# A change to a kernel

A Trainium2 kernel in raw Bass. Each change is traced through the code before it is run; then its result is given, and at the end why.

## The inputs

From the reference program:

~~~python
kernel_name = 'mk_adj_resnorm_d2_adj_r2_2e3fe5'
~~~

The reference program's inputs, by name, type and shape:

~~~text
x: float32 [5120, 64]
adj: float32 [5120, 5120]
L0_gnn_W_u: float32 [64, 64]
L0_gnn_diag_u: float32 [2048]
L0_gnn_par_u: float32 [2]
L0_gnn_W_i: float32 [64, 64]
L0_gnn_diag_i: float32 [3072]
L0_gnn_par_i: float32 [2]
L0_gnn_ln_gamma: float32 [64]
L0_gnn_ln_beta: float32 [64]
L1_gnn_weights: float32 [4, 64, 64]
L1_gnn_bias: float32 [64]
~~~

## The kernel

This version passes the check below. Parts that the changes do not touch are left out, as marked.

~~~python
import numpy as np
import concourse.bass as bass
import concourse.mybir as mybir
from concourse.alu_op_type import AluOpType as ALU
F32 = mybir.dt.float32
ACT = mybir.ActivationFunctionType
N, D = 5120, 64
USERS = 2048
P = 128
BLK = 512
SUB = BLK // P
NB = N // BLK
TILES = N // P
FUSED = 4
PLAIN = NB - FUSED
RING = NB
EPS = 1e-5
LO, HI = slice(0, D), slice(D, 2 * D)
# ... lines 19 to 23 left out
def row_blocks(s, i):
    if s == 0 and i < PLAIN:
        return ([("single", j, LO, -1) for j in range(i, PLAIN)]
                + [("pair", j, None, unit_of(0, j)) for j in range(i)])
    if s == 0:
        return [("pair", j, None, unit_of(0, j)) for j in range(PLAIN)]
    if s == 1:
        return ([("single", j, HI, unit_of(0, j)) for j in range(min(PLAIN, i), i + 1)]
                + [("pair", j, None, unit_of(1, j)) for j in range(NB - 1, i, -1)])
    if s == 2:
        return ([("single", i, LO, unit_of(1, i))]
                + [("pair", j, None, unit_of(2, j)) for j in range(i)])
    js = list(range(NB - 1, i - 1, -1))
    if i == NB - 2:
        js.reverse()
    return [("single", j, HI, unit_of(2, j)) for j in js]
AHEAD = {NB: [(NB, 0), (NB, 1), (NB, 2), (NB + 1, 0), (NB + 1, 1), (NB + 1, 2)],
         2 * NB: [(2 * NB + 1, 0), (2 * NB + 2, 0)],
         3 * NB: [(3 * NB + 1, 0)]}
EARLY = [block for blocks in AHEAD.values() for block in blocks]
def sweep_order():
    for u in range(UNITS):
        row = row_blocks(*row_of(u))
        own = [m for m in range(len(row)) if (u, m) not in EARLY]
        work = [("block", *block) for block in AHEAD.get(u, [])]
        at_once = not work and row[own[0]][3] == u - 1
        work += [("block", u, m) for m in own]
        work.insert(0 if at_once else 1, ("turn", u, 0))
        yield from work
def has(kind, u):
    return any(b[0] == kind for b in row_blocks(*row_of(u)))
def stays(j):
    return j == NB - 1
def dve_sums(u):
    return row_of(u) != (3, 0)
def act_sums(u):
    s, i = row_of(u)
    return s > 0 or i >= PLAIN
def act_saves(u):
    return row_of(u)[0] < 3 and has("pair", u)
def upto(flag, u):
    return sum(flag(v) for v in range(u + 1))
def both(u):
    return has("single", u) and has("pair", u)
def projection(u):
    return u - NB
def projections_in(u):
    if u == 2 * NB:
# ... lines 72 to 82 stand in the diff
class Steps:
    def __init__(self, eng, sem):
        self.eng, self.sem, self.base, self.n = eng, sem, 0, 0
    def link(self, ins):
        self.n += 1
        ins.then_inc(self.sem, 1)
        self.eng.wait_ge(self.sem, self.base + self.n)
def build(nc, a_nat, a_tr, x, xT, diag, rows, weights, out):
    from contextlib import ExitStack
    ctx = ExitStack()
    with ctx:
        def sb(name, shape):
            return ctx.enter_context(nc.sbuf_tensor(name, shape, F32))
        def sem(name):
            return ctx.enter_context(nc.semaphore(name))
        ring = sb("ring", [P, RING, SUB, BLK])
        kept = sb("kept", [P, NB, SUB, BLK])
        ops = sb("ops", [P, TILES, 2 * D])
        acc = sb("acc", [P, TILES, D])
        save = sb("save", [P, NB, BLK])
        sums = sb("sums", [P, 2, BLK])
        tmp = sb("tmp", [P, SUB, D])
        work = sb("work", [P, SUB, D])
        pfused = sb("pfused", [P, SUB, D])
        result = pfused
        feat = sb("feat", [P, BLK])
        ident = sb("ident", [P, P])
        w_pair = sb("w_pair", [P, 2 * D])
        w_z = sb("w_z", [P, 2 * D])
        w_w = sb("w_w", [P, 2 * D])
        rows_sb = sb("rows_sb", [P, 3 * D + 4])
        gamma_sb, beta_sb, bias_sb = (rows_sb[:, n * D:(n + 1) * D] for n in range(3))
        par_sb = rows_sb[:, 3 * D:]
        diag_sb, coef = sb("diag_sb", [P, TILES]), sb("coef", [P, 2])
# ... lines 117 to 130 stand in the diff
        inputs_in = sem("inputs_in")
        weights_ready = sem("weights_ready")
# ... lines 133 to 143 stand in the diff
        h_done = sem("h_done")
        h_saved = sem("h_saved")
        blocks_used = sem("blocks_used")
        singles_done = sem("singles_done")
        row_done = sem("row_done")
        sum_a, sum_d = sem("sum_a"), sem("sum_d")
        saved = sem("saved")
        row_turned = sem("row_turned")
        row_ready = sem("row_ready")
        pair_turned = sem("pair_turned")
        feat_ready = sem("feat_ready")
        proj_done = sem("proj_done")
        proj_used = sem("proj_used")
        var_ready, rstd_ready = sem("var_ready"), sem("rstd_ready")
        dve_step = sem("dve_step")
        result_ready = sem("result_ready")
        stored = sem("stored")
        block = ctx.enter_context(nc.Block())
        INPUTS = 3
# ... lines 163 to 204 stand in the diff
            for n, part in enumerate(PARTS):
                nodes = slice(part.start * P, part.stop * P)
                sp.dma_start(xT_sb[:, nodes], xT[:, nodes]).then_inc(xT_in[n], 16)
                sp.dma_start(acc_half[:, :, part], x_half[:, :, part]).then_inc(x_in[n], 16)
# ... lines 209 to 221 stand in the diff
                i, row = row_of(u)[1], row_blocks(*row_of(u))
                j = row[m][1]
# ... lines 224 to 234 stand in the diff
                    gone.append((singles_done, upto(both, u)))
                else:
                    counted += 1
# ... lines 238 to 245 stand in the diff
            def transposes(into, src):
                for a in range(SUB):
                    ins = nc.tensor.transpose(bank[into][:, a * P:(a + 1) * P], src(a), ident[:, :])
                return ins
            pe.wait_ge(inputs_in, 16 * INPUTS)
# ... lines 251 to 274 stand in the diff
                    pe.wait_ge(slice_kept, SUB * (turned_before(q, b) + 1))
# ... lines 276 to 327 stand in the diff
                    pe.wait_ge(row_ready, u + 1)
# ... lines 329 to 335 stand in the diff
                if upto(act_sums, v):
                    pe.wait_ge(sum_a, upto(act_sums, v))
                if v < 2 * NB:
                    ins = transposes(into, lambda a: sums[:, v % 2, a * P:(a + 1) * P])
                else:
                    if v == 2 * NB:
                        pe.wait_ge(weights_ready, 1)
                    for a in range(SUB):
                        ins = nc.tensor.matmul(bank[into][:, a * P:(a + 1) * P],
                                               sums[:, v % 2, a * P:(a + 1) * P],
                                               (w_z if v < 3 * NB else w_w)[:, :], start=True, stop=True)
                ins.then_inc(row_turned, 1)
            def project_turn(v):
                w, i = projection(v), row_of(v)[1]
                need_row(v)
# ... lines 351 to 357 stand in the diff
                if w == 0:
                    pe.wait_ge(weights_ready, 1)
                pe.wait_ge(feat_ready, w + 1)
# ... lines 361 to 367 stand in the diff
                ins.then_inc(proj_done, 1)
            begun, project_now = set(), []
            for what, u, m in sweep_order():
                s, i = row_of(u)
                row = row_blocks(s, i)
                if what == "turn":
                    turn_last(u)
                    project_now = projections_in(u)
                    for v in project_now[:-1]:
                        project_turn(v)
                        project(v)
                    if project_now:
                        project_turn(project_now[-1])
                    continue
                kind, j, half, need = row[m]
                singles = [m for m, b in enumerate(row) if b[0] == "single"]
                pairs = [m for m, b in enumerate(row) if b[0] == "pair"]
                if u not in begun:
# ... lines 386 to 402 stand in the diff
                    pe.wait_ge(col_ready, COLS + 1 - min(LEFT[-1] - j, 2))
# ... lines 404 to 411 stand in the diff
                    ins = single(single_bank_of(u), lambda a: ops[:, SUB * j + a, half], block_of,
                                 m == singles[0], m == singles[-1])
                else:
                    for a in range(SUB):
                        ins = nc.tensor.matmul(bank[PAIR_BANK + u % 2][:, :], ops[:, SUB * j + a, :],
                                               block_of(a), start=m == pairs[0] and a == 0,
                                               stop=m == pairs[-1] and a == SUB - 1)
                if m == len(row) - 1:
                    ins.then_inc(row_done, 1)
                elif both(u) and m == singles[-1]:
# ... lines 422 to 429 stand in the diff
            turn_last(UNITS)
        @block.scalar
# ... lines 432 to 458 stand in the diff
                    act.wait_ge(pair_turned, w + 1)
                    if w:
                        act.wait_ge(proj_done, w)
                    copy(feat[:, :], bank[TURN_BANK][:, :]).then_inc(feat_ready, 1)
            def store(v):
                i = row_of(v)[1]
                act.wait_ge(result_ready, v - 3 * NB + 1)
                act.dma_start(out[:, SUB * i:SUB * (i + 1), :], result[:, :, :]).then_inc(stored, 16)
            for u in range(UNITS):
                s, i = row_of(u)
                feats(u)
                if u >= 3 * NB + 2:
                    store(u - 2)
                if both(u):
                    act.wait_ge(singles_done, upto(both, u))
                else:
                    act.wait_ge(row_done, u + 1)
                if u < 2:
                    act.wait_ge(col_turned, COLS)
                else:
                    act.wait_ge(row_turned, u - 1)
                single_bank, pair_bank = bank[single_bank_of(u)], bank[PAIR_BANK + u % 2]
# ... lines 481 to 487 stand in the diff
                    elif s == 2:
                        ins = copy(into[HI], single_bank[HI, :])
                    elif i:
                        ins = copy(into[LO], single_bank[LO, :])
                    else:
                        ins = copy(into, single_bank[:, :])
                    ins.then_inc(sum_a, 1)
                if act_saves(u):
                    act.wait_ge(row_done, u + 1)
                    act.wait_ge(sum_d, upto(dve_sums, u))
                    if upto(act_sums, u):
                        act.wait_ge(sum_a, upto(act_sums, u))
                    half = LO if s == 1 else HI
                    copy(save[half, i, :], pair_bank[half, :]).then_inc(saved, 1)
            store(UNITS - 2)
            store(UNITS - 1)
            act.wait_ge(stored, 16 * NB)
        @block.vector
        def _(dve):
            steps = Steps(dve, dve_step)
            link = steps.link
            add = lambda to, a, b: nc.vector.tensor_tensor(to, a, b, ALU.add)
            mul = lambda to, a, b: nc.vector.tensor_tensor(to, a, b, ALU.mult)
            def over_rows(v, n=SUB):
                return v.unsqueeze(1).to_broadcast([P, n, D])
            dve.wait_ge(inputs_in, 16 * INPUTS)
            mul(coef[:, 0:1], par_sb[:, 0:1], par_sb[:, 1:2])
            link(mul(coef[:, 1:2], par_sb[:, 2:3], par_sb[:, 3:4]))
            for n, part in enumerate((diag_sb[:, 0:USERS // P], diag_sb[:, USERS // P:])):
                ins = nc.vector.tensor_scalar(part, part, coef[:, n:n + 1], None, ALU.mult)
            link(ins)
            for g in range(GROUPS):
                if g * SUB in (PARTS[0].start, PARTS[1].start):
                    dve.wait_ge(x_in[g > 0], 16)
                dve.wait_ge(xw_done, g + 1)
# ... lines 523 to 530 stand in the diff
            nc.vector.scalar_tensor_tensor(acc[:, :, :], acc[:, :, :], 2.0, over_rows(beta_sb, TILES),
                                           ALU.mult, ALU.add).then_inc(col_ready, 1)
            dve.wait_ge(const_step, 3)
            for half in (LO, HI):
                nc.vector.tensor_tensor(w_pair[:, half], w10_in, w32_in, ALU.subtract)
                nc.vector.tensor_scalar(w_w[:, half], w33_in, 2.0, None, ALU.mult)
            nc.vector.tensor_scalar(w_z[:, HI], w22_in, 2.0, None, ALU.mult)
            add(w_z[:, LO], ident[:, LO], ident[:, HI]).then_inc(weights_ready, 1)
# ... lines 539 to 582 stand in the diff
            done, per = steps.n, LANES
            with dve.Fori(1, FUSED) as q:
                steps.base, steps.n = done + per * (q - 1), 0
                turn(q, False)
# ... lines 587 to 598 stand in the diff
                norms += 1
                for a in range(SUB):
                    ins = nc.vector.bn_stats(stats[:, a, :], src[:, a, :])
                link(ins)
                for a in range(SUB):
                    ins = nc.vector.bn_aggr(mv[:, a, :], stats[:, a, :])
                link(ins)
                nc.vector.tensor_scalar(veps[:, :], mv[:, :, 1], EPS, None, ALU.add).then_inc(var_ready, 1)
                dve.wait_ge(rstd_ready, norms)
                for a in range(SUB):
                    ins = nc.vector.tensor_scalar(to[:, a, :], src[:, a, :], mv[:, a, 0:1], rstd[:, a:a + 1],
                                                  ALU.subtract, ALU.mult)
                return ins
            def use_projection(v):
                w, i = projection(v), row_of(v)[1]
                rows = slice(SUB * i, SUB * (i + 1))
                dve.wait_ge(proj_done, w + 1)
                link(add(acc[:, rows, :], halves(PROJ_BANK)[0], over_rows(bias_sb)))
                add(acc[:, rows, :], acc[:, rows, :], ops[:, rows, HI]).then_inc(proj_used, 1)
                dve.wait_ge(proj_used, w + 1)
# ... lines 619 to 624 stand in the diff
                    dve.wait_ge(row_done, u + 1)
                if u < 2:
                    dve.wait_ge(col_turned, COLS)
                else:
                    dve.wait_ge(row_turned, u - 1)
                single_bank, pair_bank = bank[single_bank_of(u)], bank[PAIR_BANK + u % 2]
                into = sums[:, u % 2, :]
                if dve_sums(u):
# ... lines 633 to 639 stand in the diff
                        found = (s == 1 and i > 0) or (s == 2 and i < NB - 1) or s == 3
                        first = single_bank[part, :]
                        if found:
                            dve.wait_ge(saved, upto(act_saves, unit_of(s - 1, i)))
                    if found:
                        ins = add(into[part], first, save[part, i, :])
                    else:
                        ins = nc.vector.tensor_copy(into[part], first)
                    if both(u):
                        link(ins)
                        dve.wait_ge(row_done, u + 1)
                        ins = add(into[end], pair_bank[end, :], into[end])
                    ins.then_inc(sum_d, 1)
                dve.wait_ge(row_turned, u + 1)
                low, high = halves(single_bank_of(u))
                t0, sum_of = ops[:, rows, HI], acc[:, rows, :]
                if s < 2:
                    link(nc.vector.tensor_copy(tmp[:, :, :], high))
                if s == 0:
                    v = work[:, :, :]
                    link(add(v, low, tmp[:, :, :]))
                    link(norm(v, v))
                    link(mul(v, v, over_rows(gamma_sb)))
                    link(add(v, v, sum_of))
                    norm(t0, v).then_inc(row_ready, 1)
                elif s == 1:
                    add(ops[:, rows, LO], low, tmp[:, :, :]).then_inc(row_ready, 1)
                elif s == 2:
                    add(sum_of, high, sum_of)
                    nc.vector.scalar_tensor_tensor(t0, low, 2.0, t0, ALU.mult, ALU.subtract
                                                   ).then_inc(row_ready, 1)
                else:
                    add(work[:, :, :], high, sum_of).then_inc(row_ready, 1)
                    if u > 3 * NB:
                        dve.wait_ge(stored, 16 * (u - 3 * NB))
                dve.wait_ge(row_ready, u + 1)
                if s == 3:
                    norm(result, work).then_inc(result_ready, 1)
                    dve.wait_ge(result_ready, u - 3 * NB + 1)
                for v in projections_in(u + 1):
                    use_projection(v)
        @block.gpsimd
        def _(pool):
            nc.gpsimd.memset(minus_half[:, :], -0.5).then_inc(const_step, 1)
            nc.gpsimd.memset(ident[:, :], 0.0).then_inc(const_step, 1)
            pool.wait_ge(const_step, 2)
            nc.gpsimd.affine_select(out=ident[:, :], in_=ident[:, :], compare_op=ALU.not_equal, fill=1.0,
                                    base=0, pattern=[[-1, P]], channel_multiplier=1).then_inc(const_step, 1)
            pool.wait_ge(xw_done, GROUPS)
            for part in (slice(0, NB // 2), slice(NB // 2, NB)):
                nc.gpsimd.memset(save[:, part, :], 0.0).then_inc(h_saved, 1)
            with pool.Fori(0, NORMS) as n:
                pool.wait_ge(var_ready, n + 1)
                nc.gpsimd.tensor_tensor(rstd[:, :], veps[:, :], minus_half[:, :], ALU.pow).then_inc(rstd_ready, 1)
def kernel(x, adj, L0_gnn_W_u, L0_gnn_diag_u, L0_gnn_par_u, L0_gnn_W_i, L0_gnn_diag_i, L0_gnn_par_i,
           L0_gnn_ln_gamma, L0_gnn_ln_beta, L1_gnn_weights, L1_gnn_bias):
    import concourse.bacc as bacc
    from concourse.bass_utils import run_bass_kernel_spmd
# ... lines 698 to 703 stand in the diff
        return lay(v.reshape(-1, P).T)
    arrays = {
        "a_nat": blocks(adj), "a_tr": blocks(adj.T),
        "x": lay(x.reshape(TILES, P, D).transpose(1, 0, 2)), "xT": lay(x.reshape(2, N // 2, D).transpose(0, 2, 1)).reshape(P, N // 2),
# ... lines 708 to 714 stand in the diff
    build(nc, t["a_nat"], t["a_tr"], t["x"], t["xT"], t["diag"], t["rows"], t["weights"], out)
    r = run_bass_kernel_spmd(nc, [arrays], core_ids=[0])
    return lay(r.results[0]["out"].transpose(1, 0, 2)).reshape(N, D)
~~~

## The check

Each version is built for the chip and then run in the instruction-level simulator with its race detector on. The run must end, and the outputs must be finite and agree with the reference within bounds. A version can fail by a data race, a semaphore race, a deadlock, NaN or inf, wrong values, a read of memory that it has not written, or a refusal by the build. The simulator fills memory that was never written with NaN and refuses most reads of bytes that still belong to an earlier tile.

## Change 1, to the kernel above

~~~diff
--- before.py
+++ after.py
@@ -72,11 +72,23 @@
         return [u - 2, u - 1]
     return [u - 2] if NB <= u - 2 < 2 * NB - 2 else []
 LANES = 2
-LEFT = tuple(range(FUSED, PLAIN))
+LEFT = (FUSED, FUSED + 1)
+assert LEFT[-1] == PLAIN - 1
 COLS = NB
-LAST_H = ({2: 0, 4: 1, 6: 2, 8: 3}, {2: 4, 5: 5, 8: 6}, {1: 7, 2: 8, 3: 9})
+LEFTS = NB // 2
+LEFT_SPLIT = (2, 3)
+LEFT_FIRST = ((0, 6, (0, 4)), (0, 7, (0, 4)), (0, 8, (0, 4)), (1, 9, (0, 2)))
+LEFT_LAST = ((0, 9, (0, 4)), (1, 9, (2, 4)))
+OTHERS = NB + LEFTS
+SHIFT = len(LEFT_FIRST) - LEFTS
+LAST_H = ((0, 1), (0, 2), (0, 3), (0, 4), (1, 1), (1, 2), (1, 3), (2, 1), (2, 2), (3, 1))
+assert len(LAST_H) == NB
 ALL_H = FUSED * NB
-ALL_PLAIN = NB * FUSED
+def left_of(k, q):
+    n = 0 if k < LEFT_SPLIT[0] else 1
+    return n, LEFT_SPLIT[n] * (q - 1) + k - n * LEFT_SPLIT[0], (0, SUB)
+def h_before(i):
+    return ZEROED + (FUSED - 1) * NB + i + 1
 def by_pe(b):
     return b % 2 == 1
 ZEROED = 2
@@ -117,14 +129,16 @@
         stats, mv = sb("stats", [P, SUB, 6]), sb("mv", [P, SUB, 2])
         veps, rstd, minus_half = sb("veps", [P, SUB]), sb("rstd", [P, SUB]), sb("minus_half", [P, SUB])
         xT_sb = save[:, 0:NB // 2, :].rearrange("p b c -> p (b c)")
-        w_in = feat[:, 0:6 * D]
-        w_ui, w10_in, w32_in, w22_in, w33_in = (w_in[:, a * D:b * D] for a, b in (
-            (0, 2), (2, 3), (3, 4), (4, 5), (5, 6)))
+        w_in = feat[:, 0:8 * D]
+        w_ui, w_ii, w10_in, w32_in, w22_in, w33_in = (w_in[:, a * D:b * D] for a, b in (
+            (0, 2), (2, 4), (4, 5), (5, 6), (6, 7), (7, 8)))
         bank = [ctx.enter_context(nc.psum_tensor(f"bank{n}", [P, BLK], F32)) for n in range(8)]
         PAIR_BANK, TURN_BANK, PROJ_BANK = 4, 6, 7
-        COL_BANK = 3
+        LEFT_BANK = 2
+        e_feat = feat[:, :].rearrange("p (k a f) -> p k a f", k=2, a=SUB)
+        e_left = (e_feat[:, 0], e_feat[:, 1], work[:, :, :], e_feat[:, 0], e_feat[:, 1])
         def single_bank_of(u):
-            return (u + 2) % 4
+            return u % 4
         loaded = [sem(f"loaded{n}") for n in range(RING)]
         xT_in = [sem(f"xT_in{n}") for n in range(2)]
         x_in = [sem(f"x_in{n}") for n in range(2)]
@@ -133,11 +147,12 @@
         const_step = sem("const_step")
         xw_done = sem("xw_done")
         e_ready = sem("e_ready")
-        plain_used = sem("plain_used")
+        others_used = sem("others_used")
         fused_done = sem("fused_done")
         slice_turned = sem("slice_turned")
         slice_kept = sem("slice_kept")
         block_kept = sem("block_kept")
+        e_placed = sem("e_placed")
         col_out = sem("col_out")
         col_turned = sem("col_turned")
         col_ready = sem("col_ready")
@@ -163,42 +178,62 @@
         NORMS = 3 * NB
         GROUPS = TILES // SUB // 2
         def group_bank(g):
-            return (0, 2, 4, 6, 4)[g]
-        def slot_of(b, lane):
-            return (LANES * b + lane) % RING
-        def loads_of(q, b, lane):
-            return LANES * NB // RING * q + (LANES * b + lane) // RING + 1
-        def plain_count(q, b):
-            return NB * q + b + 1
+            return (4, 5, 6, 7, 3)[g]
+        HALF = RING // 2
+        def fused_slot(b):
+            return b % HALF
+        def fused_loads(q, b):
+            return NB // HALF * q + b // HALF + 1
+        def plain_place(b, first):
+            return b + b // 2 + (0 if first else SHIFT)
+        def left_place(k, first):
+            return 3 * k + 2 + (0 if first else SHIFT)
+        LAST_PLACES = tuple(OTHERS + SHIFT + n for n in range(len(LEFT_LAST)))
+        def other_slot(g):
+            return HALF + g % HALF
+        def other_loads(q, g):
+            return OTHERS // HALF * q + g // HALF + 1
+        def others_count(q, g):
+            return OTHERS * q + g + 1
         def turned_before(q, b):
             return NB // 2 * q + b // 2
         def turned_count(q, lane):
             return LANES * q + lane + 1
+        G = LAST_PLACES[-1] + 1 - HALF
+        FREED = (fused_slot(5), fused_slot(6), fused_slot(7), other_slot(G), other_slot(G + 1),
+                 other_slot(G + 2), fused_slot(9), other_slot(G + 3), other_slot(G + 4), fused_slot(8))
+        assert sorted(FREED) == list(range(RING))
         PARTS = (slice(0, 2 * SUB), slice(2 * SUB, TILES // 2))
         x_half = x.rearrange("p (h t) d -> p h t d", h=2)
         acc_half = acc[:, :, :].rearrange("p (h t) d -> p h t d", h=2)
         @block.sync
         def _(sp):
-            def load(slot, src):
-                sp.dma_start(ring[:, slot], src).then_inc(loaded[slot], 16)
-            def wait_used(q, m):
-                b, lane = m // LANES, m % LANES
-                if lane:
-                    sp.wait_ge(plain_used, plain_count(q, b))
-                elif by_pe(b):
+            def load(slot, src, slices=(0, SUB)):
+                part = slice(*slices)
+                sp.dma_start(ring[:, slot, part], src[:, part]).then_inc(loaded[slot], 16)
+            def block_at(at):
+                return a_nat[bass.ds(at, 1)].rearrange("o p (a c) -> p (o a) c", a=SUB)
+            def wait_fused(q, b):
+                if by_pe(b):
                     sp.wait_ge(slice_turned, SUB * (turned_before(q, b) + 1))
                 else:
                     sp.wait_ge(block_kept, turned_before(q, b) + 1)
+            def load_other(q, g, at, slices=(0, SUB)):
+                if g >= HALF or not isinstance(q, int):
+                    sp.wait_ge(others_used, others_count(q, g - HALF))
+                load(other_slot(g), block_at(at), slices)
             def turn(q, first):
-                for m in range(LANES * NB):
-                    b, lane = m // LANES, m % LANES
-                    col = (q + PLAIN, q)[lane]
-                    if m >= RING:
-                        wait_used(q, m - RING)
+                for b in range(NB):
+                    if b >= HALF:
+                        wait_fused(q, b - HALF)
                     elif not first:
-                        wait_used(q - 1, m + LANES * NB - RING)
-                    load(slot_of(b, lane), a_nat[bass.ds(col * NB + b, 1)].rearrange("o p c -> p (o c)")
-                         .rearrange("p (a c) -> p a c", a=SUB))
+                        wait_fused(q - 1, b + NB - HALF)
+                    load(fused_slot(b), block_at((q + PLAIN) * NB + b))
+                    load_other(q, plain_place(b, first), q * NB + b)
+                    k = b // 2
+                    if b % 2 and not (first and k >= len(LEFT_FIRST)):
+                        n, row, slices = LEFT_FIRST[k] if first else left_of(k, q)
+                        load_other(q, left_place(k, first), LEFT[n] * NB + row, slices)
             sp.dma_start(w_in, weights).then_inc(inputs_in, 16)
             sp.dma_start(diag_sb[:, :], diag).then_inc(inputs_in, 16)
             sp.dma_start(rows_sb[:, :], rows.partition_broadcast(P)).then_inc(inputs_in, 16)
@@ -209,13 +244,8 @@
             turn(0, True)
             with sp.Fori(1, FUSED) as q:
                 turn(q, False)
-            for n, col in enumerate(LEFT):
-                for b in range(NB):
-                    if n == 0:
-                        wait_used(FUSED - 1, LANES * NB - RING + b)
-                    else:
-                        sp.wait_ge(plain_used, ALL_PLAIN + b + 1)
-                    load(b, a_nat[col * NB + b].rearrange("p (a c) -> p a c", a=SUB))
+            for g, (n, row, slices) in zip(LAST_PLACES, LEFT_LAST):
+                load_other(FUSED - 1, g, LEFT[n] * NB + row, slices)
             gone = []
             counted = 0
             for what, u, m in sweep_order():
@@ -224,11 +254,14 @@
                 if what == "turn" or stays(j):
                     continue
                 n = len(gone)
-                if n < RING:
-                    sp.wait_ge(plain_used, ALL_PLAIN + NB + n + 1)
-                else:
+                slot = FREED[n % RING]
+                if n >= RING:
                     sp.wait_ge(*gone[n - RING])
-                load(n % RING, a_tr[i * NB + j].rearrange("p (a c) -> p a c", a=SUB))
+                elif slot < HALF:
+                    wait_fused(FUSED - 1, HALF + slot)
+                else:
+                    sp.wait_ge(others_used, others_count(FUSED - 1, G + (slot - other_slot(G)) % HALF))
+                load(slot, a_tr[i * NB + j].rearrange("p (a c) -> p a c", a=SUB))
                 if m == len(row) - 1:
                     gone.append((row_done, u + 1))
                 elif both(u) and row[m][0] == "single" and row[m + 1][0] == "pair":
@@ -238,8 +271,8 @@
                     gone.append((blocks_used, counted))
         @block.tensor
         def _(pe):
-            def single(into, lhs, rhs, first=True, last=True):
-                for a in range(SUB):
+            def single(into, lhs, rhs, first=True, last=True, slices=(0, SUB)):
+                for a in range(*slices):
                     ins = nc.tensor.matmul(bank[into][LO if a % 2 == 0 else HI, :], lhs(a), rhs(a),
                                            start=first and a < 2, stop=last and a >= 2)
                 return ins
@@ -251,24 +284,21 @@
             for g in range(GROUPS):
                 if g * SUB in (PARTS[0].start, PARTS[1].start):
                     pe.wait_ge(xT_in[g > 0], 16)
-                if g == 4:
-                    pe.wait_ge(e_ready, 2 * 3)
                 for a in range(SUB):
                     t = SUB * g + a
-                    for n, half in enumerate((LO, HI)):
-                        ins = nc.tensor.matmul(bank[group_bank(g) + n][:, a * P:(a + 1) * P],
-                                               xT_sb[half, t * P:(t + 1) * P], w_ui[half, :],
-                                               start=True, stop=True)
+                    ins = nc.tensor.matmul(bank[group_bank(g)][:, a * P:(a + 1) * P],
+                                           xT_sb[:, t * P:(t + 1) * P], w_ui if t * P < USERS else w_ii,
+                                           start=True, stop=True)
                 ins.then_inc(xw_done, 1)
-            def column_block(b, slot, at, into):
-                pe.wait_ge(loaded[slot], at)
-                return single(into, lambda a: ops[:, SUB * b + a, HI], lambda a: ring[:, slot, a, :],
-                              b == 0, b == NB - 1)
-            def turn_column(out, count, lane):
+            def column_block(slot, loads, into, operand, start, stop, slices=(0, SUB)):
+                pe.wait_ge(loaded[slot], 16 * loads)
+                return single(into, operand, lambda a: ring[:, slot, a, :], start, stop, slices)
+            def e_rows(b):
+                return lambda a: ops[:, SUB * b + a, HI]
+            def turn_column(out, lane):
                 pe.wait_ge(col_out, out)
-                pe.wait_ge(col_ready, count)
-                transposes(COL_BANK, lambda a: sums[:, lane, a * P:(a + 1) * P]).then_inc(col_turned, 1)
-            def add_h(q, b):
+                transposes(TURN_BANK + lane, lambda a: sums[:, lane, a * P:(a + 1) * P]).then_inc(col_turned, 1)
+            def add_h(q, b, into=PAIR_BANK):
                 if b == 0:
                     pe.wait_ge(col_ready, turned_count(q, 0) + 1)
                 if by_pe(b):
@@ -276,52 +306,70 @@
                 else:
                     pe.wait_ge(block_kept, turned_before(q, b) + 1)
                 pe.wait_ge(h_saved, ZEROED + NB * q + b - 1)
-                single(PAIR_BANK + b % 2, lambda a: pfused[:, a, :],
+                single(into + b % 2, lambda a: pfused[:, a, :],
                        lambda a: kept[:, b, a, :]).then_inc(h_done, 1)
             def turn_block(q, b, slices, first):
                 for k in slices:
                     before = SUB * turned_before(q, b) + k
                     if not (first and before < 2):
                         pe.wait_ge(slice_kept, before - 1)
-                    transposes(TURN_BANK + k % 2, lambda a: ring[:, slot_of(b, 0), a, k * P:(k + 1) * P]
+                    transposes(TURN_BANK + k % 2, lambda a: ring[:, fused_slot(b), a, k * P:(k + 1) * P]
                                ).then_inc(slice_turned, 1)
             def turn(q, first):
                 for b in range(NB):
-                    if first and b in (0, 1, 4):
-                        pe.wait_ge(e_ready, {0: 2, 1: 8, 4: 2 * GROUPS}[b])
+                    if first and b in (0, 1, 2, 4):
+                        pe.wait_ge(e_ready, {0: 1, 1: 4, 2: 8, 4: 2 * GROUPS}[b])
                     if first and b == 1:
                         pe.wait_ge(const_step, 3)
                     if b == 0 and not first:
                         pe.wait_ge(col_out, LANES * q)
                     for lane in range(LANES):
-                        ins = column_block(b, slot_of(b, lane), 16 * loads_of(q, b, lane), lane)
+                        if lane == 0:
+                            slot, loads = fused_slot(b), fused_loads(q, b)
+                        else:
+                            g = plain_place(b, first)
+                            slot, loads = other_slot(g), other_loads(q, g)
+                        ins = column_block(slot, loads, lane, e_rows(b), b == 0, b == NB - 1)
                         if lane:
-                            ins.then_inc(plain_used, 1)
+                            ins.then_inc(others_used, 1)
                         elif b == NB - 1:
                             ins.then_inc(fused_done, 1)
                         if b == 0 and not first:
-                            turn_column(LANES * q, turned_count(q - 1, lane), lane)
+                            if lane == 0:
+                                pe.wait_ge(slice_kept, SUB * turned_before(q, 0))
+                            turn_column(LANES * q, lane)
                         if b and lane == 0 and not first:
                             add_h(q - 1, b - 1)
                         if b and by_pe(b - 1):
+                            if b == 2 and lane == 0 and not first:
+                                pe.wait_ge(col_ready, LANES * q + 1)
                             turn_block(q, b - 1, (2 * lane, 2 * lane + 1), first)
+                    k = b // 2
+                    if b % 2 and first and k < len(LEFT_FIRST):
+                        n, row, slices = LEFT_FIRST[k]
+                        g = left_place(k, first)
+                        column_block(other_slot(g), other_loads(q, g), LEFT_BANK + n, e_rows(row),
+                                     n not in (m for m, _, _ in LEFT_FIRST[:k]), False, slices
+                                     ).then_inc(others_used, 1)
+                    elif b % 2 and not first:
+                        n = left_of(k, 1)[0]
+                        g = left_place(k, first)
+                        pe.wait_ge(e_placed, LEFTS * (q - 1) + k + 1)
+                        column_block(other_slot(g), other_loads(q, g), LEFT_BANK + n,
+                                     lambda a: e_left[k][:, a, :], False, False).then_inc(others_used, 1)
                 if not first:
                     add_h(q - 1, NB - 1)
                 turn_block(q, NB - 1, range(SUB), first)
             turn(0, True)
             with pe.Fori(1, FUSED) as q:
                 turn(q, False)
-            pe.wait_ge(col_out, LANES * FUSED)
-            q = FUSED - 1
-            for n in range(len(LEFT)):
-                for b in range(NB):
-                    column_block(b, b, 16 * (LANES * FUSED + n + 1), n).then_inc(plain_used, 1)
-                    if n == 0 and b < 2:
-                        turn_column(LANES * FUSED, turned_count(q, b), b)
-                    if n == 1 and b == 1:
-                        turn_column(COLS - 1, COLS - 1, 0)
-                    if b in LAST_H[n]:
-                        add_h(q, LAST_H[n][b])
+            pe.wait_ge(slice_kept, SUB * ALL_H // 2)
+            for lane in range(LANES):
+                n, row, slices = LEFT_LAST[lane]
+                g = LAST_PLACES[lane]
+                column_block(other_slot(g), other_loads(FUSED - 1, g), LEFT_BANK + n, e_rows(row),
+                             False, True, slices).then_inc(others_used, 1)
+                turn_column(LANES * FUSED, lane)
             state = {"n": 0, "ready": 0}
             def need_row(u):
                 if u + 1 > state["ready"]:
@@ -329,7 +377,10 @@
                     state["ready"] = u + 1
             def turn_last(u):
                 if u == 0:
-                    return turn_column(COLS, COLS, 1)
+                    for lane in range(LANES):
+                        pe.wait_ge(col_ready, COLS - LANES + lane + 2)
+                        turn_column(COLS - LANES + lane + 1, lane)
+                    return
                 v = u - 1
                 into = single_bank_of(v)
                 pe.wait_ge(sum_d, upto(dve_sums, v))
@@ -351,7 +402,7 @@
                 if w:
                     pe.wait_ge(feat_ready, w)
                 else:
-                    pe.wait_ge(slice_kept, SUB * ALL_H // 2)
+                    pe.wait_ge(h_saved, ZEROED + ALL_H)
                 transposes(TURN_BANK, lambda a: ops[:, SUB * i + a, :]).then_inc(pair_turned, 1)
             def project(v):
                 w = projection(v)
@@ -361,7 +412,7 @@
                 if w:
                     pe.wait_ge(proj_used, w)
                 else:
-                    pe.wait_ge(slice_kept, SUB * ALL_H // 2)
+                    pe.wait_ge(h_saved, ZEROED + ALL_H)
                 for a in range(SUB):
                     ins = nc.tensor.matmul(bank[PROJ_BANK][:, a * P:(a + 1) * P], feat[:, a * P:(a + 1) * P],
                                            w_pair[:, :], start=True, stop=True)
@@ -386,17 +437,15 @@
                     begun.add(u)
                     if u >= 4:
                         need_row(u - 4)
-                    elif u == 1:
-                        pe.wait_ge(col_ready, COLS + 1)
-                    elif u:
-                        pe.wait_ge(col_out, COLS)
+                    else:
+                        pe.wait_ge(col_out, LANES * FUSED if u < LEFT_BANK else COLS)
                 if pairs and m == pairs[0]:
                     before = [v for v in range(u) if v % 2 == u % 2 and has("pair", v)]
                     if before:
                         pe.wait_ge(sum_d, upto(dve_sums, before[-1]))
                         pe.wait_ge(saved, upto(act_saves, before[-1]))
                     else:
-                        pe.wait_ge(h_saved, ZEROED + ALL_H)
+                        pe.wait_ge(h_saved, ZEROED + (FUSED - 1) * NB)
                 if need >= 0:
                     need_row(need)
                 if s == 0 and kind == "single":
@@ -404,8 +453,12 @@
                 if stays(j):
                     block_of = lambda a: kept[:, i, a, :]
                 else:
-                    slot, times = state["n"] % RING, state["n"] // RING
-                    pe.wait_ge(loaded[slot], 16 * (NB + times + 1))
+                    slot, times = FREED[state["n"] % RING], state["n"] // RING
+                    if slot < HALF:
+                        before = fused_loads(FUSED - 1, HALF + slot)
+                    else:
+                        before = other_loads(FUSED - 1, G + (slot - other_slot(G)) % HALF)
+                    pe.wait_ge(loaded[slot], 16 * (before + times + 1))
                     block_of = lambda a: ring[:, slot, a, :]
                     state["n"] += 1
                 if kind == "single":
@@ -422,8 +475,11 @@
                     ins.then_inc(singles_done, 1)
                 elif not stays(j):
                     ins.then_inc(blocks_used, 1)
-                if u == 0 and m in LAST_H[2]:
-                    add_h(FUSED - 1, LAST_H[2][m])
+                if (u, m) in LAST_H:
+                    b = LAST_H.index((u, m))
+                    if b == 0:
+                        pe.wait_ge(col_ready, COLS + 1)
+                    add_h(FUSED - 1, b, TURN_BANK)
                 if project_now:
                     project(project_now[-1])
                     project_now = []
@@ -432,27 +488,38 @@
         def _(act):
             def copy(to, src):
                 return nc.scalar.activation(to, src, ACT.Copy)
-            def column_out(lane, done, at, turned):
+            def column_out(lane, done, at, turned, from_bank=0):
                 act.wait_ge(done, at)
                 if turned is not None:
                     act.wait_ge(col_turned, turned)
-                copy(sums[:, lane, :], bank[lane][:, :]).then_inc(col_out, 1)
+                copy(sums[:, lane, :], bank[from_bank + lane][:, :]).then_inc(col_out, 1)
             def keep(q, b):
                 for k in range(SUB):
                     act.wait_ge(slice_turned, SUB * turned_before(q, b) + k + 1)
                     copy(kept[:, b, k, :], bank[TURN_BANK + k % 2][:, :]).then_inc(slice_kept, 1)
+            def place_e(q, k):
+                row = left_of(k, q)[1]
+                copy(e_left[k], ops[:, bass.ds(SUB * row, SUB), HI]).then_inc(e_placed, 1)
             def turn(q, first):
+                if not first:
+                    for k in range(3):
+                        place_e(q, k)
                 for b in range(NB - 1):
                     if by_pe(b):
                         keep(q, b)
-                for lane, (done, at) in enumerate(((fused_done, q + 1), (plain_used, NB * (q + 1)))):
+                        if b in (1, 3) and not first:
+                            place_e(q, 3 + b // 2)
+                for lane, (done, at) in enumerate((
+                        (fused_done, q + 1), (others_used, others_count(q, plain_place(NB - 1, first))))):
                     column_out(lane, done, at, None if first else turned_count(q - 1, lane))
                 keep(q, NB - 1)
             turn(0, True)
+            act.wait_ge(e_ready, 2 * GROUPS)
+            act.wait_ge(weights_ready, 1)
             with act.Fori(1, FUSED) as q:
                 turn(q, False)
             for n in range(len(LEFT)):
-                column_out(n, plain_used, ALL_PLAIN + NB * (n + 1), turned_count(FUSED - 1, n))
+                column_out(n, others_used, others_count(FUSED - 1, LAST_PLACES[n]), turned_count(FUSED - 1, n), LEFT_BANK)
             def feats(u):
                 for v in projections_in(u):
                     w = projection(v)
@@ -481,7 +548,7 @@
                 into = sums[:, u % 2, :]
                 if act_sums(u):
                     if s == 0:
-                        act.wait_ge(h_saved, ZEROED + ALL_H)
+                        act.wait_ge(h_saved, h_before(i))
                         ins = copy(into[HI], save[HI, i, :])
                     elif s == 1:
                         ins = copy(into[LO], single_bank[LO, :])
@@ -523,8 +590,8 @@
                 for n in range(2):
                     at = SUB * (g + GROUPS * n)
                     part = slice(at, at + SUB)
-                    product = bank[group_bank(g) + n][:, :].rearrange("p (a f) -> p a f", f=2 * D)
-                    link(mul(work[:, :, :], product[:, :, LO if at * P < USERS else HI],
+                    product = bank[group_bank(g)][:, :].rearrange("p (a f) -> p a f", f=2 * D)
+                    link(mul(work[:, :, :], product[:, :, (LO, HI)[n]],
                              diag_sb[:, part].unsqueeze(2).to_broadcast([P, SUB, D])))
                     add(ops[:, part, HI], work[:, :, :], acc[:, part, :]).then_inc(e_ready, 1)
                     dve.wait_ge(e_ready, 2 * g + n + 1)
@@ -539,44 +606,44 @@
             def halves(n):
                 v = bank[n][:, :].rearrange("p (a f) -> p a f", f=2 * D)
                 return v[:, :, LO], v[:, :, HI]
-            def fold_column(count, col, fused):
+            def fold_column(count, lane, col, fused):
                 dve.wait_ge(col_turned, count)
-                low, high = halves(COL_BANK)
+                low, high = halves(TURN_BANK + lane)
                 link(nc.vector.tensor_copy(tmp[:, :, :], high))
                 if fused:
                     add(pfused[:, :, :], low, tmp[:, :, :])
                 add(ops[:, bass.ds(SUB * col, SUB), LO], low, tmp[:, :, :]).then_inc(col_ready, 1)
                 dve.wait_ge(col_ready, count + 1)
             def fold_first(q):
-                fold_column(turned_count(q, 0), PLAIN + q, True)
-                fold_column(turned_count(q, 1), q, False)
-            def save_h(q, b):
+                fold_column(turned_count(q, 0), 0, PLAIN + q, True)
+                fold_column(turned_count(q, 1), 1, q, False)
+            def save_h(q, b, source=PAIR_BANK):
                 dve.wait_ge(h_done, NB * q + b + 1)
                 dve.wait_ge(h_saved, ZEROED + NB * q + b)
-                add(save[:, b, :], bank[PAIR_BANK + b % 2][:, :], save[:, b, :]).then_inc(h_saved, 1)
+                add(save[:, b, :], bank[source + b % 2][:, :], save[:, b, :]).then_inc(h_saved, 1)
             def turn_squares(q, b, rows):
-                src = ring[:, slot_of(b, 0)].rearrange("p a (k c) -> p a k c", c=P)
+                src = ring[:, fused_slot(b)].rearrange("p a (k c) -> p a k c", c=P)
                 dst = kept[:, b].rearrange("p k (a c) -> p a k c", c=P)
-                dve.wait_ge(loaded[slot_of(b, 0)], 16 * loads_of(q, b, 0))
+                dve.wait_ge(loaded[fused_slot(b)], 16 * fused_loads(q, b))
                 for r in rows:
                     for c in range(P // 32):
                         part_r, part_c = slice(32 * r, 32 * r + 32), slice(32 * c, 32 * c + 32)
                         ins = nc.vector.transpose(dst[part_c, :, :, part_r], src[part_r, :, :, part_c])
                 return ins
-            def finish_squares(q, b):
-                dve.wait_ge(plain_used, plain_count(q, b))
+            def finish_squares(q, b, first):
+                dve.wait_ge(others_used, others_count(q, plain_place(b, first)))
                 turn_squares(q, b, (2, 3)).then_inc(block_kept, 1)
             def turn(q, first):
                 for b in range(NB):
                     if b == 0 and not first:
                         fold_first(q - 1)
-                        finish_squares(q - 1, NB - 2)
+                        turn_squares(q - 1, NB - 2, (2, 3)).then_inc(block_kept, 1)
                     if b and not first:
                         save_h(q - 1, b - 1)
                     if b % 2:
                         turn_squares(q, b - 1, (0, 1))
                     elif b:
-                        finish_squares(q, b - 2)
+                        finish_squares(q, b - 2, first)
                 if not first:
                     save_h(q - 1, NB - 1)
             turn(0, True)
@@ -587,12 +654,9 @@
                 assert steps.n == per
             steps.base, steps.n = 0, done + per * (FUSED - 1)
             fold_first(FUSED - 1)
-            finish_squares(FUSED - 1, NB - 2)
-            for n, shares in enumerate(LAST_H):
-                if n:
-                    fold_column(COLS - 2 + n, LEFT[n - 1], False)
-                for b in shares.values():
-                    save_h(FUSED - 1, b)
+            finish_squares(FUSED - 1, NB - 2, False)
+            for n, col in enumerate(LEFT):
+                fold_column(COLS - 1 + n, n, col, False)
             norms = 0
             def norm(to, src):
                 nonlocal norms
@@ -619,6 +683,9 @@
             for u in range(UNITS):
                 s, i = row_of(u)
                 rows = slice(SUB * i, SUB * (i + 1))
+                for b in range(NB):
+                    if LAST_H[b][0] == u:
+                        save_h(FUSED - 1, b, TURN_BANK)
                 if both(u):
                     dve.wait_ge(singles_done, upto(both, u))
                 else:
@@ -633,7 +700,7 @@
                     end = (LO, HI, LO, HI)[s]
                     part = slice(0, P) if s == 0 and i < PLAIN else end
                     if s == 0:
-                        dve.wait_ge(h_saved, ZEROED + ALL_H)
+                        dve.wait_ge(h_saved, h_before(i))
                         found = True
                         first = pair_bank[LO, :] if i >= PLAIN else single_bank[:, :]
                     else:
@@ -698,6 +765,7 @@
     nc = bacc.Bacc("TRN2", target_bir_lowering=False, num_devices=1, dynamic_dma_scratch_size=1024)
     lay = np.ascontiguousarray
     x, adj, W_u, W_i, W = (np.asarray(v) for v in (x, adj, L0_gnn_W_u, L0_gnn_W_i, L1_gnn_weights))
+    none = np.zeros_like(W_u)
     def blocks(m):
         return lay(m.reshape(NB, SUB, P, NB, BLK).transpose(3, 0, 2, 1, 4)).reshape(NB * NB, P, SUB * BLK)
     def by_partition(v):
@@ -708,7 +776,7 @@
         "diag": by_partition(np.concatenate([L0_gnn_diag_u, L0_gnn_diag_i])),
         "rows": np.concatenate([L0_gnn_ln_gamma, L0_gnn_ln_beta, L1_gnn_bias, L0_gnn_par_u, L0_gnn_par_i]),
         "weights": lay(np.concatenate([np.concatenate(over) for over in (
-            (W_u, W_u), (W_i, W_i), (W[1], W[0]), (W[3], W[2]), (W[2], W[2]), (W[3], W[3]))], axis=1)),
+            (W_u, none), (none, W_i), (W_i, none), (none, W_i), (W[1], W[0]), (W[3], W[2]), (W[2], W[2]), (W[3], W[3]))], axis=1)),
     }
     t = {name: nc.dram_tensor(name, a.shape, F32, kind="ExternalInput").ap() for name, a in arrays.items()}
     out = nc.dram_tensor("out", (P, TILES, D), F32, kind="ExternalOutput").ap()
~~~

### Trace

**Step 1. Hunks in order.**
- Constants: `LEFT=(4,5)`, `LEFTS=5`, `LEFT_FIRST`/`LEFT_LAST`, `OTHERS=15`, `SHIFT=-1`, new `LAST_H`, `left_of`, `h_before`.
- Buffers: `w_in` grows to 8*D of `feat`; `e_left` views over `feat` and `work`; `LEFT_BANK=2`; `COL_BANK` goes; `single_bank_of` becomes `u % 4`.
- Semaphores: `plain_used` becomes `others_used`; `e_placed` is new.
- Indices: `group_bank`, `fused_slot`, `plain_place`, `left_place`, `other_slot`, `FREED`.
- SP: ring split 5+5, partial loads, tail loads, sweep loads through `FREED`.
- PE: one matmul per tile for xw, left blocks inside turns, column turns into banks 6/7, new tail, `turn_last(0)`, late `add_h` in banks 6/7.
- ACT: `place_e`, `column_out` with `from_bank`.
- DVE: `product` halves, `fold_column` by lane, `save_h` moved into the sweep.
- Host: zero-padded weights.

**Step 2. Do the places tile the ring?** First turn: plain places are 0,1,3,4,6,7,9,10,12,13 and left places 2,5,8,11, so 0..13. Later turns: plain -1,0,2,3,5,6,8,9,11,12 and left 1,4,7,10,13, so -1..13. Turn 1 therefore covers globals 14..28 and turn 3 covers 44..58. The tail is 59 and 60. `other_loads(3,14)` = 9+2+1 = 12 on slot 9, whose globals 4,9,..,59 are 12 in number. `other_loads(3,15)` = 13 on slot 5, globals 0..60 by 5, also 13. Reuse waits for `others_used` at the block five earlier. The counts agree.

**Step 3. Are all left blocks summed?** Column 0: rows 0..5 in the loop (2 per turn), 6,7,8 first, 9 last. Column 1: rows 0..8 in the loop (3 per turn), row 9 slices 0,1 first and 2,3 last. Starts come from a=0 (LO) and a=1 (HI) of the first block in each bank, stops from a=2,3 of the last. Complete.

**Step 4. xw.** `w_ui` is [W_u;0 | 0;W_i], so with `xT_sb` on 128 partitions the LO columns are the first half's product and HI the second's. `(LO, HI)[n]` matches. `w_ii` serves t=16..19, which are items. 8*64 = 512 columns fit `feat`. Bank 3 holds group 4; its first left use is at b=7, after `e_ready` 10 at b=4. Banks 6/7 hold groups 2 and 3, and `turn_block` starts at b=2 after `e_ready` 8. Row 6 at b=1 is e number 4, which is waited for; row 7 at b=3 is number 6, under 8.

**Step 5. Could `place_e` overwrite an operand PE still reads?** `w_in` is dead after `e_ready` 10 and `weights_ready` 1, both awaited before the ACT loop. `place_e(q,3)` follows `keep(q,1)`, which awaits the transposes PE issues at b=2. The k=0 block was issued at b=1, and the Trainium skill's tensor engine page has MATMULs completing in program order. k=4 follows `keep(q,3)` likewise, with k=1 read at b=3. The next turn's `place_e` 0..2 follows `keep(q,9)`, whose slices come after k=4's block at b=9. No overlap.

**Step 6. Banks 6/7 in the loop.** At b=0 PE waits for `slice_kept` 20q, then turns both lanes. Block 1's `turn_block` at b=2 waits for `col_ready` 2q+1, which is the second fold of `fold_first(q-1)`. DVE's dropped `others_used` wait for block 8 is covered by `col_turned` 2q in that fold, since PE's column matmuls precede it. SP's turn-q load b=3 needs block 8 kept, which needs only PE's b=0 of turn q, already loaded. The loop progresses.

**Step 7. Tail, PE.** `slice_kept` 80 equals 4*40/2. Lane 0 takes place 14 (`others_used` 60), then `turn_column(8, 0)`; lane 1 takes place 15 (61), then `turn_column(8, 1)`. The loop gave 3*2 = 6 increments of `col_turned`, so the tail brings it to 8. `col_out` is 8 from four turns.

**Step 8. Tail, ACT.** `column_out(n, others_used, 60/61, turned_count(3,n)=7/8, LEFT_BANK)` copies banks 2 and 3 to `sums`. `col_out` becomes 9 and 10. Both waits are met.

**Step 9. What value does `col_ready` have here?** It has one increment after `acc` is scaled, then one per `fold_column`. Each fold of number `count` ends with `dve.wait_ge(col_ready, count + 1)`. `fold_first(0..3)` are folds 1..8, so `col_ready` is 9. Then `fold_column(COLS - 1 + n, n, col, False)` with n=0 begins with `dve.wait_ge(col_turned, 9)`. Only that fold can make `col_ready` 10.

**Step 10. Who makes `col_turned` 9?** The only producer is `turn_column`, and the next call is in `turn_last(0)`. In `sweep_order`, u=0 has no AHEAD work and `row[own[0]][3]` is -1 = u-1, so the turn comes first. Its loop is `pe.wait_ge(col_ready, COLS - LANES + lane + 2)` and then `turn_column(COLS - LANES + lane + 1, lane)`. With lane=0 the wait is 10-2+0+2 = 10, and the `col_out` target is 9, which is met.

So PE waits for `col_ready` 10 before it issues column turn 9, and DVE waits for `col_turned` 9 before it gives `col_ready` 10. Could the constant be an off-by-something in this count? The passing line was `turn_column(COLS, COLS, 1)`: turn 10 waited for `col_ready` 10, meaning folds 1..9 done, and the sweep still uses `COLS + 1` = 11 for all ten folds. The numbering is therefore as counted. Turn 9 waiting for 10 asks for its own fold. Bank 6's previous reader, fold 7, would have given 8.

**Step 11. Does anything else release it?** DVE reaches the fold after `finish_squares(3, 8, False)`, and it is in order. ACT goes on to `row_done` or `singles_done` and `col_turned` COLS, which both need PE. Pool touches none of these semaphores. PE has not passed the first item of the sweep.

**Step 12. The other places, briefly.** G=11, and `FREED` gives slots 0,1,2,6,7,8,4,9,5,3, a full permutation. Late `add_h` in banks 6/7 waits for `col_ready` 11 and would be sound if reached. `block_at` merges a size-1 `o` with `a`, as the earlier form merged it with `c`; the AP is legal by shape.

**Step 13. Weighing.** The places, banks and operand copies close without a race before the tail. The circular wait between PE and DVE at column turn 9 holds on every schedule, since both values are fixed counts. The forecast is a run that stops with PE and DVE waiting on each other at the start of the sweep.

Verdict before the run: it deadlocks (chance of passing: 3 in 100).

### Result

The version deadlocked.

~~~text
DeadlockException: Deadlock detected!
simulate(): machine quiescent with 8 timeline(s) still parked — deadlock:
  Core 0: PE waits for DVE, DVE waits for PE.
  The program has branches, so an instruction said to be still to come may never run.
  Core 0: PE is stuck at I-1495 (EventSemaphore, just before kernel.py:281): col_ready (Sem127) is 9 and must be >= 10. DVE I-4065 (TensorTensor, kernel.py:576) would add 1, but comes 1 instruction after I-4063, where DVE is stuck; 1 more instruction would add to it.
  Core 0: DVE is stuck at I-4063 (TensorCopy, kernel.py:612): col_turned (Sem126) is 8 and must be >= 9. PE I-1499 (Matmult, kernel.py:281) would add 1, but comes 4 instructions after I-1495, where PE is stuck; 1 more instruction would add to it.
  Core 0: ACT is stuck at I-3406 (EventSemaphore, just before kernel.py:490): row_done (Sem132) is 0 and must be >= 1. PE I-1568 (Matmult, kernel.py:276) would add 1, but comes 60 instructions after I-1495, where PE is stuck; 39 more instructions would add to it.
  Core 0: PL is stuck at I-5125 (TensorTensor, kernel.py:760): var_ready (Sem142) is 0 and must be >= 1. DVE I-4103 (TensorScalarPtr, kernel.py:670) would add 1, but comes 25 instructions after I-4063, where DVE is stuck; 29 more instructions would add to it.
  Core 0: SP is stuck at I-393 (DMACopy, kernel.py:213): blocks_used (Sem130) is 0 and must be >= 1. PE I-1512 (Matmult, kernel.py:276) would add 1, but comes 14 instructions after I-1495, where PE is stuck; 151 more instr
~~~

## Trying a fix

Step 10 found it: PE holds at `col_ready` 9 of 10 while DVE holds at `col_turned` 8 of 9. Turn 9 needs fold 7 and turn 10 needs fold 8, the last readers of banks 6 and 7: counts 8 and 9, `COLS - LANES + lane`.

~~~diff
--- before.py
+++ after.py
@@ -379,5 +379,5 @@
                 if u == 0:
                     for lane in range(LANES):
-                        pe.wait_ge(col_ready, COLS - LANES + lane + 2)
+                        pe.wait_ge(col_ready, COLS - LANES + lane)
                         turn_column(COLS - LANES + lane + 1, lane)
                     return
~~~

Waits for 8 and 9 need only folds 7 and 8, whose turns the tail has issued, so the cycle is gone; `col_out` still guards `sums`. The late `add_h` calls still wait for `col_ready` 11 before reusing banks 6 and 7, and `h_saved` rises 33 to 42 in the order DVE saves. The sweep has not yet run with `FREED` and `LAST_H`, so a fault hidden there is the main risk. Chance of passing: 85 in 100.

The patched version passed the check.

The run confirms that the cycle is gone and that the later sweep passes; the patched version was not run on a chip. The patch cures the fault, keeps the order against the banks' readers, and gives up no part of the change. The forecast's "The sweep has not yet run with `FREED`" is partly false: SP, stuck at its eleventh sweep load, had issued its loads into all ten `FREED` slots.

## Why change 1 failed

A wait must not need an increment that follows a signal the waiter gives only after that wait: a turn may wait for the last fold that read its bank, not for the fold of its own result. The rule comes from the code and the message. Before the change, `turn_column(COLS, COLS, 1)` kept turn 10 behind folds 1 to 9 only. A chip would hang too, because both waits are fixed semaphore counts; not run on one.

The trace in hindsight. Steps 9 and 10 decided it, and both hold. The message, with PE stuck before its column turn 9, bears out step 11. The late `add_h` in banks 6 and 7, called sound if reached, was not reached in the failing run; the patched version runs it past the checker, which settles nothing about a chip.

To carry over. When a change moves work to other banks and rewrites the count that a wait asks for, recount which increments make up that count. Confirm that they take in the bank's previous reader and none that needs the result about to be produced.
